# A change to a kernel

A Trainium2 kernel in raw Bass. Each change is traced through the code before it is run; then its result is given, and at the end why.

## The inputs

The reference program's inputs, by name, type and shape:

~~~text
x: float32 [2, 256, 512]
ctx_4096: float32 [2, 512, 512]
mask_BxSxS2_ff0: float32 [2, 256, 512]
g_xattn: float32 [4]
g_ffn: float32 [4]
L0_xattn_x1_scale: float32 [1]
L0_xattn_x1_zp: float32 [1]
L0_xattn_x2_scale: float32 [1]
L0_xattn_x2_zp: float32 [1]
L0_ffn_W_org: float32 [512, 512]
L0_ffn_lora_down: float32 [8, 512, 64]
L0_ffn_lora_up: float32 [8, 64, 512]
L0_ffn_lora_keys: float32 [8, 128]
L0_ffn_Wq: float32 [128, 512]
L1_xattn_Wq: float32 [512, 4096]
L1_xattn_Wk: float32 [512, 1024]
L1_xattn_Wv: float32 [512, 1024]
L1_xattn_Wo: float32 [4096, 512]
L1_xattn_q_norm_w: float32 [128]
L1_xattn_k_norm_w: float32 [128]
L1_ffn_c1_w: float32 [16, 512]
L1_ffn_c2_w: float32 [1792, 16]
L1_ffn_w1: float32 [1792, 512]
L1_ffn_w2t: float32 [1792, 512]
L2_xattn_wq: float32 [512, 4096]
L2_xattn_wk: float32 [512, 1024]
L2_xattn_wv: float32 [512, 1024]
L2_xattn_wo: float32 [4096, 512]
L2_ffn_W: float32 [512, 512]
L2_ffn_b: float32 [512]
L2_ffn_A: float32 [4, 8, 512]
L2_ffn_Bm: float32 [4, 512, 8]
L2_ffn_Wr: float32 [4, 512]
L3_xattn_Wq: float32 [1536, 512]
L3_xattn_Wk: float32 [384, 512]
L3_xattn_Wv: float32 [384, 512]
L3_xattn_Wo: float32 [512, 1536]
L3_ffn_gate_w: float32 [513, 3]
L3_ffn_gate_b: float32 [3]
L3_ffn_w1: float32 [3, 512, 512]
L3_ffn_b1: float32 [3, 512]
L3_ffn_w2: float32 [3, 512, 512]
L3_ffn_b2: float32 [3, 512]
~~~

## The kernel

This version passes the check below. Parts that the changes do not touch are left out, as marked.

~~~python
from contextlib import ExitStack
import numpy as np
import concourse.bass as bass
from concourse import mybir
F32 = mybir.dt.float32
BF16 = mybir.dt.bfloat16
ALU = mybir.AluOpType
ACT = mybir.ActivationFunctionType
AX = mybir.AxisListType
P = 128
D = 512
DC = D // P
# ... lines 13 to 15 left out
NT = TOK // P
SC = 512
BANK = 512
GROUP = 4
# ... lines 20 to 25 left out
class Chain:
    def __init__(self, eng, sem):
        self.eng, self.sem, self.n = eng, sem, 0
    def __call__(self, ins):
        self.n += 1
        ins.then_inc(self.sem, 1)
        self.eng.wait_ge(self.sem, self.n)
class Core:
    def __init__(self, nc, ctx):
# ... lines 35 to 39 left out
        self.xn = self.sb("x_normed", [P, NT, D])
# ... lines 41 to 48 left out
        self.minus_half = self.sb("minus_half", [P, 16])
        self.gates = self.sb("gates", [P, 8])
        self.stats = self.sb("ln_stats", [P, NT, 6])
        self.meanvar = self.sb("ln_meanvar", [P, NT, 2])
        self.var_eps = self.sb("ln_var_eps", [P, NT])
        self.rstd = self.sb("ln_rstd", [P, NT])
    def sb(self, name, shape, dt=F32, ctx=None):
# ... lines 56 to 61 stand in the diff
    def __init__(self, core, turn=True):
        self.c, self.n, self.turns = core, core.norms, core.turns
        core.norms, core.turns = core.norms + 1, core.turns + turn
        if self.n == 0:
            core.ln_sems = [core.sem(f"ln_{s}") for s in (
                "stats_done", "rstd_done", "normed", "turned", "hi_done", "lo_done")]
        self.stats_done, self.rstd_done, self.normed, self.turned, self.hi_done, self.lo_done = core.ln_sems
    def wait_stats(self, eng, k):
        eng.wait_ge(self.stats_done, 2 * NT * self.n + k)
    def wait_rstd(self, eng, k):
        eng.wait_ge(self.rstd_done, 2 * self.n + k)
    def wait_normed(self, eng, k):
        eng.wait_ge(self.normed, NT * self.n + k)
    def wait_turned(self, eng, k):
        eng.wait_ge(self.turned, DC * self.turns + k)
    def wait_hi(self, eng, k):
# ... lines 78 to 101 stand in the diff
            for t in range(NT):
                if d == 0:
                    self.wait_normed(pe, t + 1)
                last = pe.transpose(c.bank(d, P, at=t * P), c.xn[:, t, d * P:(d + 1) * P], c.ident[:])
            last.then_inc(self.turned, 1)
    def scalar_hi(self, act):
        c = self.c
# ... lines 109 to 111 left out
    def vector_lo(self, dve):
        c = self.c
        for d in range(DC):
            self.wait_hi(dve, d + 1)
            dve.tensor_tensor(c.xT[1][:, d, :], c.bank(d), c.xT[0][:, d, :], ALU.subtract)\
               .then_inc(self.lo_done, 1)
    def wait_parts(self, eng):
        self.wait_hi(eng, DC)
        self.wait_lo(eng, DC)
def setup_and_quant_product(nc, core, a):
# ... lines 122 to 127 stand in the diff
        "ident_steps", "gates_done", "ctxT_hi_done", "ctxT_lo_done"))
    scal_done, q_chain, q1_done, q1_turned, q1T_done = (c.sem(n) for n in (
        "quant_scalars_done", "quant_chain", "q1_done", "q1_turned", "q1T_done"))
    q2_done, colsum_done, colsum_saved, prod_done, x_done = (c.sem(n) for n in (
        "q2_done", "colsum_done", "colsum_saved", "prod_done", "l0x_x_done"))
    with ExitStack() as st:
        ctx_nat = c.sb("context_rows", [P, NB * KT, D], ctx=st)
# ... lines 135 to 150 left out
        with nc.Block() as block:
# ... lines 152 to 159 left out
            def _(pool):
                pool.memset(c.ident[:], 0.0).then_inc(ident_steps, 1)
                pool.memset(c.ones[:], 1.0).then_inc(ident_steps, 1)
                pool.memset(c.ones16[:], 1.0).then_inc(ident_steps, 1)
                pool.memset(c.minus_half[:], -0.5).then_inc(ident_steps, 1)
                pool.wait_ge(ident_steps, 1)
                pool.affine_select(out=c.ident[:], in_=c.ident[:], compare_op=ALU.not_equal, fill=1.0,
# ... lines 167 to 177 stand in the diff
                act.activation(c.gates[:], gin[:], ACT.Tanh).then_inc(gates_done, 1)
                for d in range(DC):
                    if d == 0:
                        act.wait_ge(loaded_ctxT, 16)
                    act.activation(c.ctxT[0][:, d, :], ctxT_raw[:, d, :], ACT.Copy).then_inc(ctxT_hi, 1)
                for d in range(DC):
                    act.wait_ge(q1_turned, d + 1)
                    act.activation(q1T[:, d, :], c.bank(d), ACT.Copy).then_inc(q1T_done, 1)
            @block.vector
# ... lines 187 to 193 stand in the diff
                link(dve.tensor_scalar(kcc[:], cz[:, 0:1], cz[:, 1:2], float(SC), ALU.mult, ALU.mult))
                dve.wait_ge(gates_done, 1)
                link(dve.tensor_scalar(gss[:], qs[:, 0:1], qs[:, 2:3], c.gates[:, 0:1], ALU.mult, ALU.mult))
                for t in range(NT):
                    ln.wait_normed(dve, t + 1)
                    link(dve.tensor_scalar(q1f[:], c.xn[:, t, :], inv[:, 0:1], qs[:, 1:2], ALU.mult, ALU.add))
                    link(dve.tensor_scalar(q1f[:], q1f[:], ROUND, -ROUND, ALU.add, ALU.add))
                    link(dve.tensor_scalar(q1f[:], q1f[:], 0.0, 255.0, ALU.max, ALU.min))
                    dve.tensor_scalar(q1[:, t, :], q1f[:], -128.0, 0.0, ALU.add, ALU.add,
# ... lines 203 to 206 left out
                for k in range(NB * KT):
                    v = q2f[:, k, :]
                    link(dve.tensor_scalar(v, ctx_nat[:, k, :], inv[:, 1:2], qs[:, 3:4], ALU.mult, ALU.add))
                    link(dve.tensor_scalar(v, v, ROUND, -ROUND, ALU.add, ALU.add))
                    link(dve.tensor_scalar(v, v, 0.0, 255.0, ALU.max, ALU.min))
                    dve.tensor_scalar(q2[:, k, :], v, -128.0, None, ALU.add).then_inc(q2_done, 1)
                for b in range(NB):
                    dve.wait_ge(colsum_done, b + 1)
                    dve.tensor_scalar(csb[:, b, :], c.bank(4 + b), cz[:, 0:1], kcc[:, 0:1],
                                      ALU.mult, ALU.add).then_inc(colsum_saved, 1)
                dve.wait_ge(colsum_saved, NB)
                for t in range(NT):
                    dve.wait_ge(prod_done, t + 1)
                    link(dve.scalar_tensor_tensor(tmp[:, t, :], c.bank(t), rs2[:, t:t + 1],
# ... lines 221 to 226 stand in the diff
                for d in range(DC):
                    for t in range(NT):
                        if d == 0:
                            pe.wait_ge(q1_done, t + 1)
                        last = pe.matmul(c.bank(d, P, at=t * P), q1[:, t, d * P:(d + 1) * P], c.ident16[:],
                                         start=True, stop=True)
                    last.then_inc(q1_turned, 1)
# ... lines 234 to 245 left out
class Attention:
    UNITS = 16
    LAG = 2
    PV = LAG + 4
    WO = PV + 4
    LAST = WO + 15 - UNITS
    def __init__(self, core, tag, gate, heads, hd, latents, w_qkv, norm=False, rope=False, mask=False):
        self.w_qkv = w_qkv
        self.c, self.tag, self.gate, self.G, self.HD = core, tag, gate, heads, hd
# ... lines 255 to 275 left out
        J, T, G = len(self.jobs), self.TILES, self.G
        self.rots = sum(1 for n in names if n[0] != "V") if rope else 0
        signals = {
            "qkv_loaded": 16 * G, "wo_loaded": 16 * G, "extra_loaded": 16 * (2 * norm + 4 * rope + mask),
            "qkv_hi": 3 * G, "qkv_lo": 3 * G, "wo_hi": 4 * G, "wo_lo": 4 * G,
            "job_made": 2 * G * J, "job_raw": 2 * G * self.total["raw"], "job_act": 2 * G * self.total["act"], "job_dve": 2 * G * self.total["dve"],
            "job_pool": 2 * G * self.total["pool"], "ms_done": 4 * G * norm, "pow_done": 2 * G * norm,
            "rot_summed": 2 * G * self.rots, "scored": 16 * G, "max_done": 16 * G, "bias_done": 16 * G,
            "exp_done": 16 * G, "recip_done": 16 * G, "prob_done": 16 * G, "turned": 16 * G * T,
            "pT_hi": 16 * G * T, "pT_lo": 16 * G * T, "pv_done": 4 * G, "o_hi": 4 * G, "o_lo": 4 * G,
            "wo_made": 8 * G, "x_done": 8 * G}
        self.before, found = {}, []
# ... lines 288 to 292 left out
        (self.qkv_loaded, self.wo_loaded, self.extra_loaded, self.qkv_hi, self.qkv_lo, self.wo_hi, self.wo_lo,
         self.job_made, self.job_raw, self.job_act, self.job_dve, self.job_pool, self.ms_done, self.pow_done, self.rot_summed,
         self.scored, self.max_done, self.bias_done, self.exp_done, self.recip_done, self.prob_done, self.turned,
         self.pT_hi, self.pT_lo, self.pv_done, self.o_hi, self.o_lo, self.wo_made, self.x_done) = found
    def need(self, eng, sem, g, per, more):
        if isinstance(g, int):
            if per * g + more > 0:
                eng.wait_ge(sem, self.before[sem.name] + per * g + more)
        else:
            assert per + more > 0
            eng.wait_ge(sem, g * per + (more + self.before[sem.name]))
    def has(self, g, per, more):
        return not isinstance(g, int) or 0 <= per * g + more < per * self.G
# ... lines 306 to 321 left out
    def slot_jobs(self, g, s, after):
        half = s // 8
        if isinstance(g, int) and (g >= self.G or (g == self.G - 1 and half == 1)):
            return []
        return [(j, n, half + 1) for j, (n, at, late) in enumerate(self.jobs) if at == s % 8 and late == after]
# ... lines 327 to 331 left out
    def bank7_before(self, g, s, place, job=0):
        shift = 0
        while True:
# ... lines 335 to 339 left out
            at = g + shift if isinstance(g, int) else g
            if isinstance(g, int) and at < 0:
# ... lines 342 to 345 left out
            if place == 1:
                n = (s - self.WO) // 2
                if self.wo_bank == 7 and s % 2 == 0 and self.has(at, 8, n):
# ... lines 349 to 353 left out
    def wait_bank7(self, pe, g, last):
        if last[0] == "wo":
            self.need(pe, self.x_done, g, 8, last[1] + 1)
# ... lines 357 to 367 left out
        HD = self.HD
# ... lines 369 to 412 left out
    def pe_turn(self, pe, g, s, i):
        c, U, u = self.c, self.UNITS, s - self.LAG
        if self.has(g, U, u):
# ... lines 416 to 424 left out
    def pe_slot(self, pe, g, s, live):
        c, U = self.c, self.UNITS
        HD = self.HD
# ... lines 428 to 444 left out
        if self.has(g, 4, q):
# ... lines 446 to 463 left out
        n = (s - self.WO) // 2
        if s % 2 == 0 and self.has(g, 8, n):
            if self.wo_bank == 7:
                self.wait_bank7(pe, g, self.bank7_before(g, s, 1))
            else:
                self.need(pe, self.x_done, g, 8, n)
# ... lines 470 to 482 left out
        HD = self.HD
        return {"K": slice(0, HD), "Q": slice(2 * HD, self.W), "V": slice(HD, 2 * HD)}[self.order[part]]
    def split_parts(self, g, s):
        last = isinstance(g, int) and g >= self.G - 1
# ... lines 487 to 509 left out
        c, b, HD = self.c, ahead % 2, self.HD
# ... lines 511 to 551 left out
    def act_turned(self, act, g, s, i):
        U, u = self.UNITS, s - self.LAG
        if self.has(g, U, u):
# ... lines 555 to 562 left out
    def act_slot(self, act, g, s, live):
        c, U, HD = self.c, self.UNITS, self.HD
# ... lines 565 to 588 left out
        q = (s - self.WO + 1) // 4
        if (s - self.WO + 1) % 4 == 0 and self.has(g, 4, q):
# ... lines 591 to 605 left out
    def dve_job(self, dve, g, ahead, j, name, part=None):
        c, b, HD = self.c, ahead % 2, self.HD
# ... lines 608 to 611 left out
        if name == "N":
            if part == 0:
                self.need(dve, self.job_made, g, *made)
                dve.tensor_scalar(self.ms[:], c.bank(7, self.KB + 8), 1.0 / HD, 1e-6, ALU.mult, ALU.add)\
# ... lines 616 to 622 left out
            last = dve.tensor_tensor(self.r_parts[1][:], self.r[:, 0:self.KB], self.r_parts[0][:], ALU.subtract)
# ... lines 624 to 643 left out
        else:
            self.need(dve, self.job_act, g, *act_counts)
            last = dve.scalar_tensor_tensor(self.target(name, b, 1), self.raw(ahead, j)[:], self.qw[:, 0:1],
                                            self.target(name, b, 0), ALU.mult, ALU.subtract)
        last.then_inc(self.job_dve, 1)
    def dve_turned(self, dve, g, s, i):
        U, u = self.UNITS, s - self.LAG
        if self.has(g, U, u):
# ... lines 652 to 655 left out
            dve.tensor_tensor(self.pT[q % 2][1][:, blocks, h * P:(h + 1) * P],
                              self.c.bank(4 + m % 2, self.PER * P).rearrange("p (k q) -> p k q", q=P),
                              self.pT[q % 2][0][:, blocks, h * P:(h + 1) * P],
                              ALU.subtract).then_inc(self.pT_lo, 1)
    def dve_slot(self, dve, g, s, live):
        c, U, HD = self.c, self.UNITS, self.HD
        if live:
# ... lines 663 to 666 left out
            if self.mask:
                dve.memset(self.bias[:, s:s + 1], 0.0)
                dve.tensor_tensor_reduce(out=self.E[s % 4][:], in0=c.ps[:, lo:hi], in1=self.mask_sb[:, 2 * b + t, :],
                                         scale=1.0, scalar=-3.0e38, op0=ALU.add, op1=ALU.max,
# ... lines 671 to 680 left out
        if self.has(g, U, s - 1):
# ... lines 682 to 694 left out
        q = (s - self.WO + 1) // 4
        if (s - self.WO + 1) % 4 == 0 and self.has(g, 4, q):
            self.need(dve, self.o_hi, g, 4, q + 1)
            dve.tensor_tensor(self.oT[q % 2][1][0:HD, :], c.bank(6, BANK, HD), self.oT[q % 2][0][0:HD, :],
                              ALU.subtract).then_inc(self.o_lo, 1)
        if self.TILES == 2:
            self.dve_turned(dve, g, s, 1)
        n = (s - self.WO) // 2
        if s % 2 == 0 and self.has(g, 8, n):
            t = n // 2 % 4
# ... lines 705 to 710 stand in the diff
        for j, name, ahead in self.slot_jobs(g, s, 1):
            if name == "N" or name[0] == "R":
                self.dve_job(dve, g, ahead, j, name, 0)
    def pool_split_qkv(self, pool, g, more, part):
        cols = self.piece_cols(part)
        self.need(pool, self.qkv_hi, g, 3, 3 * more + part + 1)
        pool.tensor_tensor(self.qkv[1][:, :, cols], self.qkv_raw[:, :, cols], self.qkv[0][:, :, cols],
                           ALU.subtract).then_inc(self.qkv_lo, 1)
    def pool_job(self, pool, g, ahead, j, name):
        b, HD = ahead % 2, self.HD
        if name == "N":
            self.need(pool, self.ms_done, g, 4, 2 * ahead + 1)
            pool.tensor_tensor(self.r[:], self.ms[:], self.c.minus_half[:, 0:self.KB + 8], ALU.pow)\
# ... lines 724 to 733 left out
        elif self.rope and name[0] in "KQ":
            r = ahead * self.rots + self.count("dve", j)
            self.need(pool, self.job_dve, g, *self.through("dve", ahead, j))
            src = self.rot[r % 2][:]
            pool.tensor_tensor(src, src, self.rot2[r % 2][:], ALU.add).then_inc(self.rot_summed, 1)
        else:
            lo, hi = self.job_cols(name)
            n, parts = {"K": (hi - lo, HD), "Q": (BANK, HD), "V": ((hi - lo) * HD, P)}[name[0]]
            src = self.raw(ahead, j)[0:parts, 0:n]
# ... lines 743 to 748 stand in the diff
        if live and 7 <= s < 7 + GROUP:
            h = s - 7
            self.need(pool, self.wo_hi, g, 4, h + 1)
            pool.tensor_tensor(self.wo[1][0:self.HD, h, :], self.wo_raw[0:self.HD, h, :],
                               self.wo[0][0:self.HD, h, :], ALU.subtract).then_inc(self.wo_lo, 1)
        for j, name, ahead in self.slot_jobs(g, s, 1):
# ... lines 755 to 760 stand in the diff
        with eng.Fori(1, self.G - 1) as g:
            for s in range(self.UNITS):
                slot(eng, g, s, True)
        for s in range(self.UNITS):
            slot(eng, self.G - 1, s, True)
        for s in range(self.LAST):
            slot(eng, self.G, s, False)
    def load_qkv(self, sp, at):
        sp.dma_start(self.c.qkv_raw[:, 0:DC * self.W], self.w_qkv[:, at]).then_inc(self.qkv_loaded, 16)
    def first_load(self, sp):
        self.load_qkv(sp, slice(0, DC * self.W))
    def first_hi(self, act):
        for part in range(3):
            self.act_split_qkv(act, 0, 0, part)
    def first_lo(self, pool):
# ... lines 776 to 782 stand in the diff
            self.wo_raw, self.wo = sb("wo_raw", [P, GROUP, D]), pair("wo", [P, GROUP, D])
            self.kT = [pair(f"kT{b}", [P, self.NK]) for b in range(NB)]
            self.qT = [pair(f"qT{b}", [P, GROUP, SQ]) for b in range(NB)]
            self.v = [pair(f"v{b}", [P, self.KB, HD]) for b in range(NB)]
            self.job_sb = [sb(f"job{i}", [P, BANK]) for i in range(2)]
            self.E = [sb(f"probs{i}", [P, self.NK]) for i in range(4)]
            self.pT = [pair(f"pT{i}", [P, self.KB, GROUP * P]) for i in range(2)]
# ... lines 790 to 810 left out
            WQKV, WO = DC * self.W, GROUP * D
            with c.nc.Block() as block:
                @block.sync
                def _(sp):
# ... lines 815 to 820 left out
                    load_wo(slice(0, WO))
                    with sp.Fori(1, self.G - 1) as g:
                        self.need(sp, self.qkv_lo, g, 3, 3)
                        self.load_qkv(sp, bass.ds(g * WQKV + WQKV, WQKV))
                        self.need(sp, self.wo_lo, g, 4, 0)
                        load_wo(bass.ds(g * WO, WO))
                    self.need(sp, self.wo_lo, self.G - 1, 4, 0)
# ... lines 828 to 834 stand in the diff
                @block.scalar
                def _(act):
                    ln.scalar_hi(act)
                    if loads:
                        self.need(act, self.extra_loaded, 0, 0, 16 * len(loads))
                    for j, (name, *_) in enumerate(self.jobs):
                        self.act_raw(act, 0, 0, j, name)
                        self.act_job(act, 0, 0, j, name)
# ... lines 843 to 849 stand in the diff
                    for j, (name, *_) in enumerate(self.jobs):
                        self.dve_job(dve, 0, 0, j, name, 0)
# ... lines 852 to 857 stand in the diff
                        ln.tensor_turn(pe)
                        ln.wait_parts(pe)
                    for j, (name, *_) in enumerate(self.jobs):
                        before = [i for i in range(j) if self.job_bank(i) == self.job_bank(j)]
                        self.pe_job(pe, 0, 0, j, name, ("job", before[-1], 0) if before else None)
                        if name == self.names[0] == "K0":
                            ln.tensor_turn(pe)
                            ln.wait_parts(pe)
                    self.rounds(pe, self.pe_slot)
class Pieces:
# ... lines 868 to 870 left out
    def add(self, name, shape, raw=None):
# ... lines 872 to 881 left out
        act.activation(hi[:], raw[:], ACT.Copy).then_inc(self.hi_done, 1)
    def low(self, eng, i, done=None):
        raw, hi, lo, _ = self.items[i]
        eng.wait_ge(self.hi_done, i + 1)
        eng.tensor_tensor(lo[:], raw[:], hi[:], ALU.subtract).then_inc(done or self.lo_done, 1)
    def wait(self, pe, i):
        pe.wait_ge(self.hi_done, i + 1)
# ... lines 889 to 895 stand in the diff
        "coef_done"))
    h_done, h_scaled, h_hi, h_lo, out_done, x_done = (S(n) for n in (
        "h_done", "h_scaled", "h_hi", "h_lo", "out_done", "x_done"))
    with ExitStack() as st:
        w = Pieces(c, "l0f", st)
        _, down = w.add("down", [P, DC, E * R])
        _, worg = w.add("worg", [P, DC, D])
        _, up = w.add("up", [P, E * R // P, D])
# ... lines 904 to 911 left out
        with nc.Block() as block:
            @block.sync
            def _(sp):
                w.load(sp, 0, a["l0_down"])
                sp.dma_start(wq[:], a["l0_wq"]).then_inc(small, 16)
                sp.dma_start(keys[:], a["l0_keys"]).then_inc(small, 16)
                w.load(sp, 1, a["l0_worg"])
                w.load(sp, 2, a["l0_up"])
# ... lines 920 to 932 stand in the diff
                ln.scalar_hi(act)
                for i in (1, 2):
                    w.scalar_hi(act, i)
                for b in range(NB):
                    act.wait_ge(bias_done, 1)
                    act.activation(coef[:, b, :], c.bank(5, E, at=b * E), ACT.Exp, bias=bias[:, b:b + 1],
                                   scale=float(K) ** -0.5, accum_out=sums[:, b:b + 1]).then_inc(exp_done, 1)
                for m in range(M):
                    act.wait_ge(h_scaled, m + 1)
                    act.activation(hT[0][:, m, :], hf[:, m, :], ACT.Copy).then_inc(h_hi, 1)
                after.first_hi(act)
# ... lines 944 to 950 stand in the diff
                       .then_inc(mean_done, 1)
                dve.wait_ge(q_done, 1)
                for b in range(NB):
                    dve.tensor_scalar(q_all[:, b, :], c.bank(4, 1, at=b).to_broadcast([K, P]), 1.0 / SQ, None,
                                      ALU.mult).then_inc(q_rep, 1)
                dve.wait_ge(score_done, 1)
                link(dve.reduce_max(top[:], c.bank(5, NB * E).rearrange("p (b e) -> p b e", b=NB), AX.X))
# ... lines 958 to 964 left out
                for m in range(M):
                    dve.wait_ge(h_done, m + 1)
                    for b in range(NB):
                        last = dve.tensor_scalar(hf[:, m, b * SQ:(b + 1) * SQ], c.bank(m, SQ, at=b * SQ),
                                                 rowc[:, b, m:m + 1], None, ALU.mult)
                    last.then_inc(h_scaled, 1)
                for t in range(NT):
# ... lines 972 to 977 stand in the diff
                ln.wait_parts(pe)
                pe.wait_ge(mean_done, DC)
                pe.wait_ge(small, 32)
                for d in range(DC):
                    last = pe.matmul(c.bank(4, NB), wq[:, d, :], xm[:, d, :], start=d == 0, stop=d == DC - 1)
                last.then_inc(q_done, 1)
                w.wait(pe, 0)
# ... lines 985 to 1000 left out
                w.wait(pe, 2)
                pe.wait_ge(h_lo, M)
                for t in range(NT):
                    for m in range(M):
                        last = three(pe, c.bank(4 + t), [v[:, m, t * P:(t + 1) * P] for v in hT],
                                     [v[:, m, :] for v in up], False, m == M - 1)
                    last.then_inc(out_done, 1)
# ... lines 1008 to 1014 stand in the diff
        "key_done", "mask_done"))
    mT_done, h_done, h_saved, h_masked, h_hi, h_lo, out_used, out_done, x_done = (S(n) for n in (
        "mask_turned", "h_done", "h_saved", "h_masked", "h_hi", "h_lo", "out_used", "out_done", "x_done"))
    with ExitStack() as st:
        w = Pieces(c, "l1f", st)
        lo_by_vector = S("w_lo_by_vector")
        sb = lambda name, shape, dt=F32: c.sb(f"l1f_{name}", shape, dt, st)
        w1_raw = sb("w1_raw", [P, DC * F])
        w1 = [w.add(f"w1_{d}", [P, F], w1_raw[:, d * F:(d + 1) * F])[1] for d in range(DC)]
        h_all = w1_raw[:].rearrange("p (m t) -> p m t", t=TOK)
        w2_raw = sb("w2_raw", [P, M // 2, D])
        w2 = [w.add(f"w2_{i}", [P, M // 2, D], w2_raw)[1] for i in range(2)]
# ... lines 1027 to 1034 left out
        with nc.Block() as block:
            @block.sync
            def _(sp):
# ... lines 1038 to 1040 left out
                sp.dma_start(rev[:], a["place_value"]).then_inc(small, 16)
                for d in range(DC):
                    w.load(sp, d, a["l1_w1"][:, d, :])
                w.load(sp, DC, a["l1_w2"][:, 0:M // 2, :])
                after.first_load(sp)
                sp.wait_ge(w.lo_done, 3)
                w.load(sp, DC + 1, a["l1_w2"][:, M // 2:M, :])
            @block.gpsimd
# ... lines 1049 to 1061 stand in the diff
                for d in range(DC):
                    ln.wait_lo(act, d + 1)
                    act.activation(c.xn[:, d, :], c.bank(d), ACT.Copy).then_inc(xf_done, 1)
                w.scalar_hi(act, 0)
                act.wait_ge(u_done, 1)
                act.activation(u[:], c.bank(4), ACT.Copy).then_inc(u_saved, 1)
                for i in range(1, DC + 1):
                    w.scalar_hi(act, i)
                for m in range(M):
# ... lines 1071 to 1074 left out
                    if m == 9:
                        after.first_hi(act)
                for m in range(M):
                    act.wait_ge(h_masked, m + 1)
                    if m >= 2:
                        act.wait_ge(out_used, m - 1)
                    act.activation(hT[m % 2][0][:], hf[m % 2][:], ACT.Copy).then_inc(h_hi, 1)
# ... lines 1082 to 1088 stand in the diff
                dve.wait_ge(small, 48)
                for t in range(NT):
                    dve.wait_ge(inter_done, t + 1)
                    link(dve.reduce_max(mx[:], inter, AX.X))
                    dve.tensor_tensor(eq[:], inter, mx[:].unsqueeze(2).to_broadcast([P, BL, SP_]),
                                      ALU.is_equal).then_inc(eq_done, 1)
                    dve.wait_ge(eq_done, t + 1)
# ... lines 1096 to 1100 left out
                for m in range(M):
                    dve.wait_ge(h_saved, m + 1)
                    dve.wait_ge(mT_done, m + 1)
                    if m >= 2:
                        dve.wait_ge(h_lo, m - 1)
                    dve.tensor_tensor(hf[m % 2][:], h_all[:, m, :], c.bank(m % 2), ALU.mult).then_inc(h_masked, 1)
                for t in range(NT):
# ... lines 1108 to 1113 stand in the diff
                pe.wait_ge(small, 48)
                for d in range(DC):
                    pe.wait_ge(xf_done, d + 1)
                    last = pe.matmul(c.bank(4), c1[:, d, :], c.xn[:, d, :], start=d == 0, stop=d == DC - 1)
                last.then_inc(u_done, 1)
                pe.wait_ge(u_saved, 1)
                for t in range(NT):
# ... lines 1121 to 1155 left out
                    for t in range(NT):
                        last = three(pe, c.bank(4 + t), [v[:, t * P:(t + 1) * P] for v in hT[m % 2]],
                                     [v[:, m % (M // 2), :] for v in w2[m // (M // 2)]], m == 0, m == M - 1)
                        if m == M - 1:
                            last.then_inc(out_done, 1)
                    if m < M - 1:
                        last.then_inc(out_used, 1)
# ... lines 1163 to 1169 stand in the diff
                       "mix_turned", "mix_hi", "mix_lo", "out_done", "x_done"))
    with ExitStack() as st:
        w = Pieces(c, "l2f", st)
        _, ar = w.add("a_wr", [P, DC, G])
        _, wt = w.add("w", [P, DC, D])
        bm_raw, bm = w.add("bm", [P, D])
        sb = lambda name, shape, dt=F32: c.sb(f"l2f_{name}", shape, dt, st)
# ... lines 1177 to 1182 left out
        ga = c.bank(4, NT * G).rearrange("p (t g) -> p t g", t=NT)
        with nc.Block() as block:
            @block.sync
            def _(sp):
                w.load(sp, 0, a["l2_awr"])
                w.load(sp, 1, a["l2_w"])
                sp.wait_ge(zeroed, 2)
                sp.dma_start(bm_raw[0:E * R, :], a["l2_bm"]).then_inc(w.items[2][3], 16)
                sp.dma_start(bias[:], a["l2_b"]).then_inc(small, 16)
                after.first_load(sp)
            @block.gpsimd
# ... lines 1194 to 1203 stand in the diff
                ln.scalar_hi(act)
                for i in (1, 2):
# ... lines 1206 to 1219 stand in the diff
                dve.tensor_tensor(e[:], ga[:, :, E * R:], each(top, E), ALU.subtract).then_inc(sub_done, 1)
                dve.wait_ge(exp_done, 1)
                link(dve.reduce_sum(sums[:], e[:], AX.X))
                link(dve.reciprocal(sums[:], sums[:]))
                link(dve.tensor_scalar(sums[:], sums[:], 2.0, None, ALU.mult))
                link(dve.tensor_tensor(e[:], e[:], each(sums, E), ALU.mult))
                dve.wait_ge(zeroed, 1)
                for t in range(NT):
                    dve.tensor_tensor(gp[:, t, 0:E * R].rearrange("p (e r) -> p e r", e=E),
                                      ga[:, t, 0:E * R].rearrange("p (e r) -> p e r", e=E),
                                      e[:, t, :].unsqueeze(2).to_broadcast([P, E, R]), ALU.mult).then_inc(gp_done, 1)
                dve.wait_ge(gp_hi, 1)
                dve.tensor_tensor(gpT[1][:], c.bank(5), gpT[0][:], ALU.subtract).then_inc(gp_lo, 1)
                dve.wait_ge(small, 16)
                for t in range(NT):
                    dve.wait_ge(out_done, t + 1)
# ... lines 1236 to 1241 stand in the diff
                ln.wait_parts(pe)
                w.wait(pe, 0)
                for t in range(NT):
                    for d in range(DC):
                        last = three(pe, c.bank(4, G, at=t * G), [v[:, d, t * P:(t + 1) * P] for v in c.xT],
                                     [v[:, d, :] for v in ar], d == 0, d == DC - 1)
                last.then_inc(ga_done, 1)
# ... lines 1249 to 1256 left out
                last.then_inc(gp_turned, 1)
                w.wait(pe, 2)
                pe.wait_ge(gp_lo, 1)
                for t in range(NT):
                    last = three(pe, c.bank(t), [v[:, t * P:(t + 1) * P] for v in gpT], [v[:] for v in bm],
                                 False, True)
                    last.then_inc(out_done, 1)
# ... lines 1264 to 1270 stand in the diff
                       "exp_done", "picks_done", "picks_repeated", "coef_done"))
    pre_done, act_done, a_hi, a_lo, out_done, x_done = (
        S(n) for n in ("pre_done", "act_done", "act_hi", "act_lo", "out_done", "x_done"))
    with ExitStack() as st:
        w = Pieces(c, "l3f", st)
        w1, w2 = [], []
        for e in range(E):
            w1.append(w.add(f"w1_{e}", [P, DC, D])[1])
            w2.append(w.add(f"w2_{e}", [P, M, D])[1])
        _, gw = w.add("gate_w", [P, DC, E])
# ... lines 1281 to 1295 left out
        with nc.Block() as block:
# ... lines 1297 to 1299 left out
                for dst, name in ((b1, "l3_b1"), (b2, "l3_b2"), (gw_last, "l3_gate_w_last"), (gb, "l3_gate_b"),
                                  (place, "place3")):
                    sp.dma_start(dst[:], a[name]).then_inc(small, 16)
                for i in order:
                    w.load(sp, i, a["l3_w1" if i % 2 == 0 else "l3_w2"][:, i // 2])
            @block.gpsimd
            def _(pool):
# ... lines 1307 to 1313 stand in the diff
                    pool.tensor_tensor(lo[:], raw[:], hi[:], ALU.subtract).then_inc(w.lo_done, 1)
                for n in range(E * M):
                    e, m = n // M, n % M
                    pool.wait_ge(a_hi, n + 1)
                    pool.tensor_tensor(aT[e % 2][1][:, m, :], af[n % 2][:], aT[e % 2][0][:, m, :], ALU.subtract)\
                        .then_inc(a_lo, 1)
            @block.scalar
# ... lines 1321 to 1350 left out
            def _(dve):
                link = Chain(dve, chain_sem)
                each = lambda v: v[:].unsqueeze(2).to_broadcast([P, NT, E])
                places = place[:].unsqueeze(1).to_broadcast([P, NT, E])
                def pick(src, value, i):
                    link(dve.reduce_max(value[:], src[:], AX.X))
                    link(dve.tensor_tensor(key[:], src[:], each(value), ALU.is_equal))
# ... lines 1358 to 1364 stand in the diff
                link(dve.reduce_sum(tot[:], c.bank(4, DC * 4).rearrange("p (d n) -> p n d", d=DC), AX.X))
                link(dve.tensor_scalar(ratio[:], tot[:, 0:4:2], 1.0 / (VIS * D), 1e-8, ALU.mult, ALU.add))
                link(dve.reciprocal(ratio[:], ratio[:]))
                link(dve.tensor_scalar(tot[:, 1:4:2], tot[:, 1:4:2], 1.0 / ((SQ - VIS) * D), None, ALU.mult))
                link(dve.tensor_tensor(ratio[:], ratio[:], tot[:, 1:4:2], ALU.mult))
                for b in range(NB):
                    link(dve.scalar_tensor_tensor(gb2[:, b, :], gw_last[:], ratio[:, b:b + 1], gb[:],
                                                  ALU.mult, ALU.add))
                dve.wait_ge(gate_made, 1)
                for b in range(NB):
                    link(dve.tensor_tensor(s[:, 2 * b:2 * b + 2, :],
                                           c.bank(5, 2 * E, at=2 * E * b).rearrange("p (t e) -> p t e", e=E),
                                           gb2[:, b, :].unsqueeze(1).to_broadcast([P, 2, E]), ALU.add))
                link(dve.reduce_max(t4[:], s[:], AX.X))
                dve.tensor_tensor(s[:], s[:], each(t4), ALU.subtract).then_inc(sub_done, 1)
# ... lines 1380 to 1384 left out
                link(dve.scalar_tensor_tensor(s2[:], picks[:, 0], -4.0, s[:], ALU.mult, ALU.add))
                pick(s2, v2, 1)
                link(dve.tensor_tensor(u4[:], v1[:], v2[:], ALU.add))
                link(dve.tensor_scalar(u4[:], u4[:], 1e-8, None, ALU.add))
# ... lines 1389 to 1401 left out
                dve.tensor_tensor(coef[:], coef[:], coef2[:], ALU.add).then_inc(coef_done, 1)
                dve.wait_ge(coef_done, 1)
                for n in range(E * NT):
                    e, t = n // NT, n % NT
                    dve.wait_ge(out_done, n + 1)
                    link(dve.tensor_tensor(tmp[n % 2][:], c.bank(4 + t), b2[:, e, :], ALU.add))
                    dve.scalar_tensor_tensor(c.x[:, t, :], tmp[n % 2][:], coef[:, t, e:e + 1], c.x[:, t, :],
                                             ALU.mult, ALU.add).then_inc(x_done, 1)
            @block.tensor
            def _(pe):
# ... lines 1412 to 1424 left out
                def down(e):
                    ready(2 + order.index(2 * e + 1))
                    pe.wait_ge(a_lo, (e + 1) * M)
                    for t in range(NT):
                        if e:
                            pe.wait_ge(x_done, (e - 1) * NT + t + 1)
# ... lines 1431 to 1465 left out
        core = Core(nc, ctx)
# ... lines 1467 to 1543 left out
~~~

## The check

Each version is built for the chip and then run in the instruction-level simulator with its race detector on. The run must end, and the outputs must be finite and agree with the reference within bounds. A version can fail by a data race, a semaphore race, a deadlock, NaN or inf, wrong values, a read of memory that it has not written, or a refusal by the build. The simulator fills memory that was never written with NaN and refuses most reads of bytes that still belong to an earlier tile. The race detector takes semaphore waits and drains, with what follows from them, as order. Queue order serves between TensorE's matmuls and transposes, except in the row-tile case below; on another engine it does not order a compute instruction's write after an earlier compute instruction's read, whatever the distance. It also counts as data races, when nothing orders them, two engines on one PSUM bank and 32-partition quadrant, reads included; two matmuls from different row tiles of one tiling mode into one bank and quadrant; and two Pool instructions in which different Q7 cores both read or both write the same 16 partitions, the cores being counted from each operand's start partition. A wait on an engine's compute instruction covers its earlier compute instructions. Most reads of SBUF or PSUM bytes last written under another tensor's name are refused, padding included.

## Change 1, to the kernel above

~~~diff
--- before.py
+++ after.py
@@ -56,6 +56,9 @@
         return (ctx or self.ctx).enter_context(self.nc.sbuf_tensor(name, shape, dt))
     def sem(self, name):
         return self.ctx.enter_context(self.nc.semaphore(name))
+    def next_norm(self):
+        this, self.coming = self.coming, LayerNorm(self)
+        return this, self.coming
     def bank(self, b, n=BANK, parts=P, at=0):
         return self.ps[0:parts, b * BANK + at:b * BANK + at + n]
 class LayerNorm:
@@ -78,24 +81,32 @@
         eng.wait_ge(self.hi_done, DC * self.turns + k)
     def wait_lo(self, eng, k):
         eng.wait_ge(self.lo_done, DC * self.turns + k)
-    def vector_norm(self, dve):
+    def vector_stats(self, dve, t):
         c = self.c
-        for t in range(NT):
-            dve.bn_stats(c.stats[:, t, :], c.x[:, t, :]).then_inc(self.stats_done, 1)
-        for t in range(NT):
-            self.wait_stats(dve, t + 1)
-            dve.bn_aggr(c.meanvar[:, t, :], c.stats[:, t, :]).then_inc(self.stats_done, 1)
-        self.wait_stats(dve, 2 * NT)
-        self.wait_rstd(dve, 2)
-        for t in range(NT):
-            dve.tensor_scalar(c.xn[:, t, :], c.x[:, t, :], c.meanvar[:, t, 0:1], c.rstd[:, t:t + 1],
-                              ALU.subtract, ALU.mult).then_inc(self.normed, 1)
-    def gpsimd(self, pool):
+        dve.bn_stats(c.stats[:, t, :], c.x[:, t, :]).then_inc(self.stats_done, 1)
+        self.wait_stats(dve, 2 * t + 1)
+        dve.bn_aggr(c.meanvar[:, t, :], c.stats[:, t, :]).then_inc(self.stats_done, 1)
+    def gpsimd(self, pool, t):
         c = self.c
-        self.wait_stats(pool, 2 * NT)
-        pool.tensor_scalar(c.var_eps[:], c.meanvar[:, :, 1], 1e-5, None, ALU.add).then_inc(self.rstd_done, 1)
-        self.wait_rstd(pool, 1)
-        pool.tensor_tensor(c.rstd[:], c.var_eps[:], c.minus_half[:, 0:NT], ALU.pow).then_inc(self.rstd_done, 1)
+        self.wait_stats(pool, 2 * t + 2)
+        pool.tensor_scalar(c.var_eps[:, t:t + 1], c.meanvar[:, t, 1:2], 1e-5, None, ALU.add)\
+            .then_inc(self.rstd_done, 1)
+        self.wait_rstd(pool, 2 * t + 1)
+        pool.tensor_tensor(c.rstd[:, t:t + 1], c.var_eps[:, t:t + 1], c.minus_half[:, 0:1], ALU.pow)\
+            .then_inc(self.rstd_done, 1)
+    def vector_norm(self, dve, t):
+        c = self.c
+        self.wait_stats(dve, 2 * t + 2)
+        self.wait_rstd(dve, 2 * t + 2)
+        dve.tensor_scalar(c.xn[:, t, :], c.x[:, t, :], c.meanvar[:, t, 0:1], c.rstd[:, t:t + 1],
+                          ALU.subtract, ALU.mult).then_inc(self.normed, 1)
+    def vector_after(self, dve, x_done, t):
+        dve.wait_ge(x_done, t + 1)
+        self.vector_stats(dve, t)
+        if t:
+            self.vector_norm(dve, t - 1)
+        if t == NT - 1:
+            self.vector_norm(dve, t)
     def tensor_turn(self, pe):
         c = self.c
         for d in range(DC):
@@ -122,6 +133,7 @@
     c = core
     KT = SC // P
     ln = LayerNorm(c, turn=False)
+    coming = c.coming = LayerNorm(c)
     loaded_x, loaded_small, loaded_ctx, loaded_ctxT = (c.sem(n) for n in (
         "loaded_x", "loaded_small", "loaded_ctx", "loaded_ctxT"))
     ident_steps, gates_done, ctxT_hi, ctxT_lo = (c.sem(n) for n in (
@@ -167,11 +179,14 @@
                                    base=0, pattern=[[-1, P]], channel_multiplier=1).then_inc(ident_steps, 1)
                 pool.wait_ge(ident_steps, 5)
                 pool.tensor_copy(c.ident16[:], c.ident[:]).then_inc(ident_steps, 1)
-                ln.gpsimd(pool)
+                for t in range(NT):
+                    ln.gpsimd(pool, t)
                 for d in range(DC):
                     pool.wait_ge(ctxT_hi, d + 1)
                     pool.tensor_tensor(c.ctxT[1][:, d, :], ctxT_raw[:, d, :], c.ctxT[0][:, d, :],
                                        ALU.subtract).then_inc(ctxT_lo, 1)
+                for t in range(NT):
+                    coming.gpsimd(pool, t)
             @block.scalar
             def _(act):
                 act.wait_ge(loaded_small, 32)
@@ -187,7 +202,10 @@
             def _(dve):
                 link = Chain(dve, q_chain)
                 dve.wait_ge(loaded_x, 16)
-                ln.vector_norm(dve)
+                for t in range(NT):
+                    ln.vector_stats(dve, t)
+                for t in range(NT):
+                    ln.vector_norm(dve, t)
                 dve.wait_ge(loaded_small, 32)
                 link(dve.reciprocal(inv[:], qs[:, 0:4:2]))
                 link(dve.tensor_scalar(cz[:], qs[:, 1:4:2], -1.0, 128.0, ALU.mult, ALU.add))
@@ -221,6 +239,7 @@
                                                   csb[:, t // 2, :], ALU.add, ALU.add))
                     dve.scalar_tensor_tensor(c.x[:, t, :], tmp[:, t, :], gss[:, 0:1], c.x[:, t, :],
                                              ALU.mult, ALU.add).then_inc(x_done, 1)
+                    coming.vector_after(dve, x_done, t)
             @block.tensor
             def _(pe):
                 pe.wait_ge(ident_steps, 6)
@@ -705,6 +724,11 @@
             self.need(dve, self.wo_made, g, 8, n + 1)
             dve.scalar_tensor_tensor(c.x[:, t, :], c.bank(self.wo_bank), c.gates[:, self.gate:self.gate + 1],
                                      c.x[:, t, :], ALU.mult, ALU.add).then_inc(self.x_done, 1)
+            if self.final(g, s):
+                self.need(dve, self.x_done, g, 8, n + 1)
+                self.coming.vector_stats(dve, t)
+                if t:
+                    self.coming.vector_norm(dve, t - 1)
         for j, name, ahead in self.last_jobs(g, s):
             if name == "N":
                 self.dve_job(dve, g, ahead, j, name, 1)
@@ -743,6 +767,9 @@
         self.need(pool, self.job_act, g, *self.through("act", ahead, j))
         low, high = dst or (self.target(name, b, 1), self.target(name, b, 0))
         pool.tensor_tensor(low, src, high, ALU.subtract).then_inc(self.job_pool, 1)
+    def final(self, g, s):
+        n = (s - self.WO) // 2
+        return isinstance(g, int) and s % 2 == 0 and n % 2 == 1 and self.has(g, 8, n) and g * 8 + n >= 8 * (self.G - 1)
     def pool_slot(self, pool, g, s, live):
         for j, name, ahead in self.slot_jobs(g, s, 0):
             self.pool_job(pool, g, ahead, j, name)
@@ -755,6 +782,8 @@
             self.pool_job(pool, g, ahead, j, name)
         for part in self.split_parts(g, s):
             self.pool_split_qkv(pool, g, 1, part)
+        if self.final(g, s):
+            self.coming.gpsimd(pool, (s - self.WO) // 4 % 4)
     def rounds(self, eng, slot):
         for s in range(self.UNITS):
             slot(eng, 0, s, True)
@@ -776,7 +805,8 @@
         for part in range(3):
             self.pool_split_qkv(pool, 0, 0, part)
     def run(self, w_o, extra):
-        c, HD, ln = self.c, self.HD, LayerNorm(self.c)
+        c, HD = self.c, self.HD
+        ln, self.coming = c.next_norm()
         with ExitStack() as st:
             sb = lambda name, shape, dt=F32: c.sb(f"{self.tag}_{name}", shape, dt, st)
             pair = lambda name, shape: [sb(f"{name}_{p}", shape, BF16) for p in ("hi", "lo")]
@@ -828,7 +858,6 @@
                     load_wo(slice((self.G - 1) * WO, self.G * WO))
                 @block.gpsimd
                 def _(pool):
-                    ln.gpsimd(pool)
                     for j, (name, *_) in enumerate(self.jobs):
                         self.pool_job(pool, 0, 0, j, name)
                     self.rounds(pool, self.pool_slot)
@@ -843,7 +872,6 @@
                     self.rounds(act, self.act_slot)
                 @block.vector
                 def _(dve):
-                    ln.vector_norm(dve)
                     ln.vector_lo(dve)
                     if loads:
                         self.need(dve, self.extra_loaded, 0, 0, 16 * len(loads))
@@ -852,6 +880,7 @@
                         if name == "N":
                             self.dve_job(dve, 0, 0, j, name, 1)
                     self.rounds(dve, self.dve_slot)
+                    self.coming.vector_norm(dve, NT - 1)
                 @block.tensor
                 def _(pe):
                     if self.names[0] != "K0":
@@ -889,7 +918,7 @@
         pe.wait_ge(self.lo_done, i + 1)
 def lora_experts(nc, core, a, after):
     c, E, R, K = core, 8, 64, 128
-    ln = LayerNorm(c)
+    ln, coming = c.next_norm()
     S = lambda n: c.sem(f"l0f_{n}")
     small, mean_done, chain_sem, q_done, q_rep, score_done, bias_done, exp_done, coef_done = (S(n) for n in (
         "small_loaded", "mean_done", "chain", "q_done", "q_repeated", "scores_done", "bias_done", "exp_done",
@@ -920,13 +949,14 @@
                 after.first_load(sp)
             @block.gpsimd
             def _(pool):
-                ln.gpsimd(pool)
                 for i in range(3):
                     w.low(pool, i)
                 for m in range(M):
                     pool.wait_ge(h_hi, m + 1)
                     pool.tensor_tensor(hT[1][:, m, :], hf[:, m, :], hT[0][:, m, :], ALU.subtract).then_inc(h_lo, 1)
                 after.first_lo(pool)
+                for t in range(NT):
+                    coming.gpsimd(pool, t)
             @block.scalar
             def _(act):
                 w.scalar_hi(act, 0)
@@ -944,7 +974,6 @@
             @block.vector
             def _(dve):
                 link = Chain(dve, chain_sem)
-                ln.vector_norm(dve)
                 ln.vector_lo(dve)
                 for d in range(DC):
                     dve.reduce_sum(xm[:, d, :], c.bank(d).rearrange("p (b s) -> p b s", b=NB), AX.X)\
@@ -972,6 +1001,7 @@
                     dve.wait_ge(out_done, t + 1)
                     dve.scalar_tensor_tensor(c.x[:, t, :], c.bank(4 + t), c.gates[:, 1:2], c.x[:, t, :],
                                              ALU.mult, ALU.add).then_inc(x_done, 1)
+                    coming.vector_after(dve, x_done, t)
             @block.tensor
             def _(pe):
                 ln.tensor_turn(pe)
@@ -1008,7 +1038,7 @@
 def sparse_rows(nc, core, a, after):
     c, F, SP_, RANK = core, 1792, 32, 16
     BL, M = F // SP_, F // P
-    ln = LayerNorm(c)
+    ln, coming = c.next_norm()
     S = lambda n: c.sem(f"l1f_{n}")
     small, zeroed, xf_done, u_done, u_saved, inter_done, chain_sem, eq_done, key_done, mask_done = (S(n) for n in (
         "small_loaded", "zeroed", "x_float_done", "u_done", "u_saved", "inter_done", "chain", "eq_done",
@@ -1049,13 +1079,14 @@
             def _(pool):
                 pool.memset(c1[:], 0.0).then_inc(zeroed, 1)
                 pool.memset(c2[:], 0.0).then_inc(zeroed, 1)
-                ln.gpsimd(pool)
                 for i in (0, 2, DC, DC + 1):
                     w.low(pool, i)
                 after.first_lo(pool)
                 for m in range(M):
                     pool.wait_ge(h_hi, m + 1)
                     pool.tensor_tensor(hT[m % 2][1][:], hf[m % 2][:], hT[m % 2][0][:], ALU.subtract).then_inc(h_lo, 1)
+                for t in range(NT):
+                    coming.gpsimd(pool, t)
             @block.scalar
             def _(act):
                 ln.scalar_hi(act)
@@ -1082,7 +1113,6 @@
             @block.vector
             def _(dve):
                 link = Chain(dve, chain_sem)
-                ln.vector_norm(dve)
                 ln.vector_lo(dve)
                 for i in (1, 3):
                     w.low(dve, i, lo_by_vector)
@@ -1108,6 +1138,7 @@
                     dve.wait_ge(out_done, t + 1)
                     dve.scalar_tensor_tensor(c.x[:, t, :], c.bank(4 + t), c.gates[:, 3:4], c.x[:, t, :],
                                              ALU.mult, ALU.add).then_inc(x_done, 1)
+                    coming.vector_after(dve, x_done, t)
             @block.tensor
             def _(pe):
                 ln.tensor_turn(pe)
@@ -1163,7 +1194,7 @@
 def gated_lora(nc, core, a, after):
     c, E, R = core, 4, 8
     G = E * R + E
-    ln = LayerNorm(c)
+    ln, coming = c.next_norm()
     S = lambda n: c.sem(f"l2f_{n}")
     small, zeroed, ga_done, chain_sem, sub_done, exp_done, gp_done, gp_turned, gp_hi, gp_lo, out_done, x_done = (
         S(n) for n in ("small_loaded", "zeroed", "proj_done", "chain", "sub_done", "exp_done", "mix_done",
@@ -1194,10 +1225,11 @@
             def _(pool):
                 pool.memset(gp[:], 0.0).then_inc(zeroed, 1)
                 pool.memset(bm_raw[:], 0.0).then_inc(zeroed, 1)
-                ln.gpsimd(pool)
                 for i in range(3):
                     w.low(pool, i)
                 after.first_lo(pool)
+                for t in range(NT):
+                    coming.gpsimd(pool, t)
             @block.scalar
             def _(act):
                 w.scalar_hi(act, 0)
@@ -1206,14 +1238,13 @@
                     w.scalar_hi(act, i)
                 act.wait_ge(sub_done, 1)
                 act.activation(e[:], e[:], ACT.Exp).then_inc(exp_done, 1)
+                after.first_hi(act)
                 act.wait_ge(gp_turned, 1)
                 act.activation(gpT[0][:], c.bank(5), ACT.Copy).then_inc(gp_hi, 1)
-                after.first_hi(act)
             @block.vector
             def _(dve):
                 link = Chain(dve, chain_sem)
                 each = lambda v, n: v[:].unsqueeze(2).to_broadcast([P, NT, n])
-                ln.vector_norm(dve)
                 ln.vector_lo(dve)
                 dve.wait_ge(ga_done, 1)
                 link(dve.reduce_max(top[:], ga[:, :, E * R:], AX.X))
@@ -1236,6 +1267,7 @@
                     link(dve.tensor_tensor(tmp[:, t, :], c.bank(t), bias[:], ALU.add))
                     dve.scalar_tensor_tensor(c.x[:, t, :], tmp[:, t, :], c.gates[:, 5:6], c.x[:, t, :],
                                              ALU.mult, ALU.add).then_inc(x_done, 1)
+                    coming.vector_after(dve, x_done, t)
             @block.tensor
             def _(pe):
                 ln.tensor_turn(pe)
@@ -1264,7 +1296,7 @@
 def routed_experts(nc, core, a):
     c, E, M = core, 3, D // P
     VIS = int(SQ * 0.3)
-    ln = LayerNorm(c)
+    ln = c.coming
     S = lambda n: c.sem(f"l3f_{n}")
     small, sel_done, abs_done, tot_done, gate_made, chain_sem, sub_done, exp_done, pick_done, pick_rep, coef_done = (
         S(n) for n in ("small_loaded", "row0_done", "abs_done", "totals_done", "gate_made", "chain", "sub_done",
@@ -1307,7 +1339,6 @@
                 pool.memset(row0[:], 0.0).then_inc(sel_done, 1)
                 pool.wait_ge(sel_done, 1)
                 pool.memset(row0[0:1, :], 1.0).then_inc(sel_done, 1)
-                ln.gpsimd(pool)
                 for n, i in enumerate([6] + order):
                     raw, hi, lo, _ = w.items[i]
                     pool.wait_ge(w.hi_done, n + 1)
@@ -1358,7 +1389,6 @@
                     link(dve.tensor_tensor(key[:], key[:], places, ALU.mult))
                     link(dve.reduce_max(t4[:], key[:], AX.X))
                     link(dve.tensor_tensor(picks[:, i], key[:], each(t4), ALU.is_equal))
-                ln.vector_norm(dve)
                 ln.vector_lo(dve)
                 dve.wait_ge(tot_done, 1)
                 dve.wait_ge(small, 80)
~~~

### Trace

1. The hunks in order.
- `next_norm` hands out the current LayerNorm and creates the following one.
- `vector_norm`/`gpsimd` become per-tile `vector_stats`, `gpsimd(t)` and `vector_norm(t)`, plus `vector_after`. Buffers: stats, meanvar, var_eps, rstd, xn. Semaphores: stats_done, rstd_done, normed.
- Setup: makes `ln` (n=0) and `coming` (n=1); Pool loops over t for both; DVE splits its loop and calls `coming.vector_after` after each x update.
- Attention `dve_slot` and `pool_slot`: when `final(g, s)` holds, they run the next norm's per-tile parts. `run` takes `next_norm()`, drops its own norm calls, and ends with `vector_norm(dve, NT - 1)`.
- `lora_experts`, `sparse_rows`, `gated_lora`: the norm moves to the end of the previous phase. In `gated_lora`, `after.first_hi(act)` moves ahead of the gp_turned wait.
- `routed_experts`: uses `c.coming` and drops its norm calls.

2. Size of NT. The TOK line is left out, but `t = n // 2 % 4` indexes the x tiles. Also `h_all` views DC*F = 7168 columns as (m t) with M = 1792/128 = 14, so t = TOK = 512 and NT = 4.

3. stats_done counts. Each norm makes 4 bn_stats and 4 bn_aggr increments, 8 in all, and `wait_stats` uses `2 * NT * self.n + k`, so the base is 8n. Now they interleave: tile t's bn_stats makes 8n+2t+1 and its bn_aggr 8n+2t+2. bn_aggr waits for 8n+2t+1, and `gpsimd` and `vector_norm` wait for 8n+2t+2. At n=0: 1,2 / 3,4 / 5,6 / 7,8. At n=1, t=0: 9 and 10. All increments come from DVE. This one closes with the base line matching.

4. rstd_done counts. Previously Pool made two increments per norm, one for var_eps over all NT columns and one for rstd, which fits `eng.wait_ge(self.rstd_done, 2 * self.n + k)`. The new `gpsimd(pool, t)` makes two per tile, and every caller covers four tiles: 8 per norm. Does any hunk alter `wait_rstd`? The first hunk ends at `class LayerNorm:` and the next starts inside `wait_hi`; `wait_rstd` lies between them, outside both. Its base is therefore still 2n, while the true base is 8n.

5. Norm 0 by hand. Pool: var_eps tile 0 makes 1, wait 1; pow makes 2. Tile 2: 5, wait 5, 6. Tile 3: 7, wait 7, 8. DVE waits for 2, 4, 6, 8. All correct, because the base is 0 either way.

6. Norm 1 by hand (setup's `coming`), Pool side. rstd_done stands at 8 once norm 0 is done. Tile 0: `pool.tensor_scalar(c.var_eps[:, t:t + 1], ...)` will make 9. `self.wait_rstd(pool, 2 * t + 1)` waits for 2+1 = 3, already true. The following pow reads `c.var_eps[:, 0:1]` just being written. Tile 1 waits for 5, tile 2 for 7; only tile 3, with 9, needs any increment of this norm, and that is tile 0's. Does Pool's queue order the read after the write? The Trainium skill's GPSIMD page says completion does not hold back the next Pool instruction, though one core working on its own 16 partitions runs its shares in turn. The checker takes waits and drains as order, and there is no other wait between these two. This pair is a probable report; the next step does not depend on it.

7. Norm 1, DVE side. In `coming.vector_after(dve, x_done, 1)`, DVE runs `vector_norm(dve, 0)`: `wait_stats` 8+2 = 10, its own increments; then `self.wait_rstd(dve, 2 * t + 2)` = 2+2 = 4, already met by norm 0. It reads `c.rstd[:, 0:1]`. Pool writes that same column by `pool.tensor_tensor(c.rstd[:, t:t + 1], ...)` after stats_done reaches 10, making increment 10 of rstd_done. Could another wait order the two? Between them DVE waits on prod_done, x_done and its chain, plus stats_done; prod_done comes from PE, colsum_saved from DVE, none from Pool after `coming.gpsimd` starts. Pool waits only on stats_done before writing. So a write on Pool and a read on DVE of the same bytes have no order. Tile 1 waits for 6, tile 2 for 8, both met as well; tile 3 waits for 10, which is only tile 0's pow. All four columns are exposed.

8. Would it be a semaphore race instead? Only Pool increments rstd_done, in queue order, and thresholds 4, 6 and 8 are met by norm 0's increments, which DVE has already observed. The wait is not ambiguous, merely too small. The memory pair is what is left unordered.

9. Attention's `final` tile numbers. WO = 2+4+4 = 10. In round G-1, s=12 gives n=1, t=0. In round G, s=0, 4, 8 give n=-5, -3, -1, hence 8(G-1)+3, +5, +7, and t = 1, 2, 3. Pool's `(s - self.WO) // 4 % 4` gives 0, 1, 2, 3 at the same slots. LAST = 10+15-16 = 9, so s=8 runs. Inside Fori, g is not an int and `final` is false. The indices close; the rstd fault recurs with larger gaps (n=2: base 4 against 16).

10. `gated_lora` on ACT. `after.first_hi` no longer follows gp_turned; Pool's `first_lo` then depends on qkv_hi earlier, and `w.low` items come from `w.scalar_hi` before it. No cycle appears in the printed lines.

11. Operand legality. `c.meanvar[:, t, 1:2]`, `c.rstd[:, t:t + 1]` and `c.minus_half[:, 0:1]` are SBUF [P, 1] operands of fp32; minus_half is memset earlier on Pool, and later waits on ident_steps 5 cover it. Pool touches no PSUM. Nothing refused is visible.

12. Weighing. The fault is in the unchanged `2 * self.n + k` against 8 increments per norm. Norm 0 is clean, and norm 1, at the end of setup, is the first to meet it: Pool's rstd (and var_eps) accesses with no effective wait. Stale rstd could also give wrong values, but the detector meets the unordered pair first, on every schedule since no order exists. No deadlock follows, because the waits are too low rather than too high. The forecast is a data race on rstd or var_eps in setup's `coming` norm.

Verdict before the run: it fails with a data race (chance of passing: 3 in 100).

### Result

The version failed with a data race.

~~~text
RaceCondition: Single-core race (core 0)
READ(ln_var_eps) without proper synchronization with prior op WRITE(ln_var_eps) which is Pool instruction #24, but this READ is only synchronized with Pool instructions through #19.
Prior Instruction I-94 :  PL TensorScalarPtr wait:S[ln_stats_done]>=10 out=[dt.float32@ln_var_eps_set:[[4, 128], [1, 1]]] in=[dt.float32@ln_meanvar_set+1:[[8, 128], [1, 1]], 0.00001] op0=AluOpType.add reverse0=False op1=AluOpType.bypass reverse1=False apply_transpose=False is_tensor_scalar_addr=False is_scalar_tensor_tensor=False is_tensor_tensor_scan=False negate_second_output=False  update:S[ln_rstd_done]++1
Current Instruction I-96 :  PL TensorTensor wait:S[ln_rstd_done]>=3 out=[dt.float32@ln_rstd_set:[[4, 128], [1, 1]]] in=[dt.float32@ln_var_eps_set:[[4, 128], [1, 1]], dt.float32@minus_half_set:[[16, 128], [1, 1]]] op=AluOpType.pow  update:S[ln_rstd_done]++1
~~~

## Trying a fix

Step 4 found this fault and step 6 its first victim. The message's `ln_rstd_done]>=3` is the base 2 plus 1, where tile 0's `ln_var_eps` write is increment 9. A repair has to give `wait_rstd` the base `2 * NT * self.n`; that one line serves both Pool and DVE.

~~~diff
--- before.py
+++ after.py
@@ -73,5 +73,5 @@
         eng.wait_ge(self.stats_done, 2 * NT * self.n + k)
     def wait_rstd(self, eng, k):
-        eng.wait_ge(self.rstd_done, 2 * self.n + k)
+        eng.wait_ge(self.rstd_done, 2 * NT * self.n + k)
     def wait_normed(self, eng, k):
         eng.wait_ge(self.normed, NT * self.n + k)
~~~

With the base 8n, norm 1 waits for 9 before tile 0's pow and for 10 before the DVE read of `rstd`, and so on through each tile. No wait exceeds the eight increments of its norm. What remains is a second fault that the first one hid: reuse of `xn`, `meanvar` or `rstd` by the next norm, the moved `after.first_hi`, or a wait cycle between DVE and Pool. These orders rest partly on left-out lines. Chance of passing: 77 in 100.

The patched version passed the check.

The run confirms that the larger base clears the reported pair and that no further fault shows in the check; the patched version was not run on a chip. The patch cures the fault: Pool and DVE now wait for increments of their own norm and tile. It adds no order beyond that and gives up nothing of the change. The other hunks passed only together, so none is proven alone, the moved `after.first_hi(act)` included.

## Why change 1 failed

The rule, from the code and the message: a wait orders a read after a write only if its threshold cannot be met before the writer's increment, or that of a later compute instruction on the writer's engine; without such a wait, another chain of waits or drains must give the order. In the kernel before the change each norm made two increments over all columns, so `2 * self.n` was right.

A chip is likely harmed too, through the same low base on DVE: `vector_norm` waits for 4 where 10 is due, and may read stale `rstd` from norm 0 (not run). For Pool's own pair the Trainium skill's GPSIMD page has each core finish its share before starting the next instruction, so harm there is unclear.

The trace in hindsight. Step 4 decided it, and step 6 named the exact pair.

Step 7 is false in "Pool waits only on stats_done before writing": the pow also waits on `rstd_done`, for 3, which is already met, so its finding stands.

The result settles step 6's open doubt: Pool's queue order did not satisfy the detector for this write and read. It also settles which buffer of step 12 comes first, `ln_var_eps`. The DVE race on `rstd` in step 7 follows from the code but was not reported; the patched version passes with neither reported. Step 2's NT = 4 was derived, since the `TOK` line is left out; the message's wait for `ln_stats_done` >= 10, which is 2 * NT + 2 in norm 1, agrees with it.

To carry over. When a change splits one operation into per-tile calls, recount the increments per use of each shared semaphore and check that the base in its unchanged wait helper uses the new count; the first use, with base 0, hides the error.
